# A change to a kernel

A Trainium2 kernel in raw Bass for eight cores. Each change is traced through the code before it is run; then its result is given, and at the end why.

## The inputs

From the reference program:

~~~python
kernel_name = 'mk_seq_postln_d1_jaxref_1024_f1c22a'
~~~

The reference program's inputs, by name, type and shape, before any split over the cores:

~~~text
L0_attn_src: float32 [2, 8192, 1024]
L0_attn_ln1_g: float32 [1024]
L0_attn_ln1_b: float32 [1024]
L0_attn_ln2_g: float32 [1024]
L0_attn_ln2_b: float32 [1024]
L0_attn_W1: float32 [1024, 4096]
L0_attn_b1: float32 [4096]
L0_attn_W2: float32 [4096, 1024]
L0_attn_b2: float32 [1024]
L0_ffn_Wg: float32 [8, 1024]
L0_ffn_bg: float32 [8]
L0_ffn_w1: float32 [8, 2048, 1024]
L0_ffn_w2: float32 [8, 1024, 1024]
~~~

## The kernel

This version passes the check below. Parts that the changes do not touch are left out, as marked.

~~~python
# ... lines 1 to 3 stand in the diff
import concourse.bass as bass
import concourse.mybir as mybir
from concourse.bass_utils import run_bass_kernel_spmd
F32 = mybir.dt.float32
BF16 = mybir.dt.bfloat16
U32 = mybir.dt.uint32
I32 = mybir.dt.int32
AF = mybir.ActivationFunctionType
ALU = mybir.AluOpType
# ... lines 13 to 18 left out
D = 1024
NT = 16
FC = 8
# ... lines 22 to 26 left out
CH = 4
CT = 512
DFF = 4096
NE = 8
EPS = 1e-5
SHIFT = 80.0
CAP = 640
HALF = CAP // 2
NST = CAP // 128
FAR = 65536.0
OB = TOK - CAP
NPAIR = CH * NP
NPRO = 11
NW1 = 5
# ... lines 41 to 46 stand in the diff
UNITS = (((3, 0, 4),), ((4, 0, 4),), ((1, 0, 2), (6, 2, 2)), ((2, 0, 3), (0, 0, 1)), ((7, 3, 1), (5, 1, 3)))
NU = len(UNITS)
WHERE = {}
for _u, _parts in enumerate(UNITS):
    _c = 0
    for _kt, _j0, _n in _parts:
        for _i in range(_n):
            WHERE[(_kt, _j0 + _i)] = (_u, _c)
# ... lines 55 to 61 stand in the diff
    return FFN0 + 64 * c + 32 + 8 * j + 4 * nb + q
def pair_slot(i):
    if i < NPRO:
        return NU * i
    c, p = divmod(i, NP)
# ... lines 67 to 77 left out
def halves_of(t):
    c, j = divmod(t, 4)
    return 5 + j if c == 0 else 8 * c + 2 * j + 2
_first = [NU * 9 - 1 + 4 * t if t < 4 else FFN0 + 64 * (t // 4 - 1) + 44 + 4 * (t % 4) for t in range(NT)]
_second = [FFN0 + 64 * (t // 4) + ((52, 56, 66, 76), (40, 48, 64, 74), (40, 48, 64, 74), (40, 48, 56, 64))[t // 4][t % 4]
           for t in range(NT)]
DIRECT = (0, 1, *range(NT - 4, NT))
NORM1 = [{_first[t] + s: t for t in range(NT)} for s in range(4)]
# ... lines 86 to 93 stand in the diff
    return TURNS[i - 1][1:] if i else None
LOAD_K, LOAD_V = {}, {}
# ... lines 96 to 115 left out
class Core:
# ... lines 117 to 139 left out
        self.xs = dt("xs", [NE * CAP, D], BF16, kind="Internal").ap()
        self.os = dt("os", [NE * CAP, D], BF16, kind="Internal").ap()
# ... lines 142 to 149 left out
    def memory(self):
        nc = self.nc
        self.at = (nc.sbuf_base + 31) // 32 * 32
        def put(name, shape, dtype, at=None):
            size = 4 if dtype in (F32, U32, I32) else 2
            for n in shape[1:]:
                size *= n
            if at is None:
                at = self.at
                self.at += (size + 31) // 32 * 32
            return nc.alloc_sbuf_tensor_at(name, shape, dtype, offset=at)
        self.idb = put("idb", [128, 128], BF16)
# ... lines 162 to 164 left out
        self.ones = put("ones", [128, 128], BF16)
        self.bgr = put("bgr", [128, NE], F32)
        self.lgt = put("lgt", [128, 2, NE], F32)
        self.v8 = put("v8", [128, 2, NE], F32)
        self.i8 = put("i8", [128, NE], U32)
        self.ek = put("ek", [128, NT, 2], F32)
        self.wts = put("wts", [128, NT, 2], F32)
        self.wmain = put("wmain", [128, NT, 2], F32)
        self.row = put("row", [128, NT, 2], F32)
# ... lines 174 to 176 left out
        self.macc = put("macc", [128, NE], BF16)
# ... lines 178 to 180 left out
        self.cnt8 = put("cnt8", [128, 32], I32)
        self.ovs = put("ovs", [128, 3, NT * 2], F32)
        self.ovi = put("ovi", [128, NT * 2], U32)
        self.stats = put("stats", [128, NT, 2], F32)
        self.inv = put("inv", [128, NT], F32)
# ... lines 186 to 191 stand in the diff
        self.w2s = put("w2s", [128, 32, D], BF16)
        hid = self.at
# ... lines 194 to 201 left out
        rows = self.at
# ... lines 203 to 213 left out
        self.xr = put("xr", [128, 2, D], F32, rows - 8192)
# ... lines 215 to 217 left out
        self.vtp = put("vtp", [128, 3, 8 * VW], BF16, tiles + 8 * 4096)
        self.e1 = (put("e1a", [128, FC, 2048], BF16, ring), put("e1b", [128, FC, 2048], BF16, arena))
# ... lines 220 to 225 stand in the diff
        end = self.at
        self.at = hid
        self.xt = put("xt", [128, 2, FC, CAP], BF16)
        self.a = put("a", [128, FC, CAP], BF16)
# ... lines 230 to 234 left out
        self.at = bf
        self.sg = put("sg", [128, 3, HALF], BF16)
# ... lines 237 to 239 left out
        self.at = end
# ... lines 241 to 254 left out
    def values(self, i):
        if i < NPRO:
            return self.vtp, i % 3, self.d_v[i % 3], 16 * (i // 3 + 1)
# ... lines 258 to 264 stand in the diff
    def banks(self):
        nc = self.nc
        def banks(*wanted):
            with ExitStack() as ctx:
                return [ctx.enter_context(nc.psum_tensor(n, [128, c], d)) for n, c, d in wanted]
        self.pyt, self.ps0, self.ps1, self.pv, self.pl = banks(
            ("pyt", 1024, BF16), ("ps0", 1024, F32), ("ps1", 1024, F32), ("pv", 1024, F32), ("pl", 512, F32))
        self.ps = (self.ps0, self.ps1)
        found = banks(("pyt_f", 1024, BF16), ("ps_f", 1024, F32), ("pr0", 512, F32), ("pr1", 512, F32))
        self.pr = found[2:4]
        self.plg, self.ppo = self.pl[:, 0:8], self.pl[:, 8:16]
        six = [(f"p{n}{i}", 512, F32) for i in range(3) for n in "gu"]
# ... lines 277 to 282 stand in the diff
        self.ovq = [sem(f"ovq{i}") for i in range(4)]
        self.ov_read = sem("ovr")
# ... lines 285 to 290 left out
        self.downed = sem("downed")
# ... lines 292 to 294 left out
        self.counted = sem("counted")
        self.turned = sem("turned")
        self.gated = sem("gated")
        self.expert_out = sem("expert_out")
# ... lines 299 to 304 left out
        self.second_weight = sem("second_weight")
        self.turn_even = sem("turn_even")
        self.silued = sem("silued")
        self.out_left = sem("out_left")
# ... lines 309 to 319 left out
        self.z_done = sem("z_done")
# ... lines 321 to 329 left out
        self.routed = sem("routed")
        self.counts = sem("counts")
        self.split = sem("split")
        self.turn_odd = sem("turn_odd")
        self.acted = sem("acted")
        self.out_right = sem("out_right")
# ... lines 336 to 341 stand in the diff
        self.scale_step = sem("scale_step")
        self.d_msk, self.d_idb, self.d_gc, self.d_back = sem("d_msk"), sem("d_idb"), sem("d_gc"), sem("d_back")
        self.d_small, self.d_wg, self.d_zero = sem("d_small"), sem("d_wg"), sem("d_zero")
        self.d_x = [sem(f"d_x{c}") for c in range(CH)]
        self.d_k = [sem(f"d_k{i}") for i in range(6)]
        self.d_v = [sem(f"d_v{i}") for i in range(5)]
        self.d_w2 = [[sem(f"d_w2{nb}{q}") for q in range(2)] for nb in range(2)]
# ... lines 349 to 353 left out
        self.d_scat = [[sem(f"d_sc{r}{k}") for k in range(2)] for r in range(2)]
        self.d_e = [[sem(f"d_e{b}_{g}") for g in range(FC // 2 + 1)] for b in range(2)]
        self.d_row = [sem(f"d_row{i}") for i in range(4)]
        self.d_os = [sem(f"d_os{i}") for i in range(NOB)]
# ... lines 358 to 366 left out
def tensor_front(k):
    pe = k.nc.tensor
    for s in range(SLOTS):
        if s in SCORES:
# ... lines 371 to 375 left out
            if i >= NPRO:
                ps = k.ps0
                pe.wait_ge(k.exped, n)
            else:
                ps = k.ps[n % 2]
# ... lines 381 to 383 left out
            for kt, j0, nb in UNITS[u]:
                for h in range(2):
                    r = slice(64 * h, 64 * h + 64)
                    ins = pe.matmul(ps[:, 512 * h + 128 * col:512 * h + 128 * (col + nb)],
# ... lines 388 to 393 left out
        if FFN0 <= s < FFN1:
            c, q = divmod(s - FFN0, 64)
            if q < 32:
# ... lines 397 to 408 left out
                for kc in range(FC):
                    ins = pe.matmul(k.pr[q % 2][:], w1[:, 128 * kc:128 * kc + 128], k.yt[:, kc, :],
                                    start=(kc == 0), stop=(kc == FC - 1))
                ins.then_inc(k.upped, 1)
            else:
                d, q = (q - 32) // 4, q % 4
                j, nb = half_tile(c, d)
# ... lines 416 to 422 left out
                for jc in range(8 * q, 8 * q + 8):
                    if d == 0 and jc == 31:
                        pe.wait_ge(k.hidden, 32 * c + 32)
                    ins = pe.matmul(k.pr[d % 2][:], k.h[:, jc, 128 * j:128 * j + 128],
                                    k.w2s[:, jc, 512 * nb:512 * nb + 512], start=(jc == 0), stop=(jc == 31))
                if q == 3:
                    ins.then_inc(k.downed, 1)
        if s in VALUES:
            i, tiles = VALUES[s]
            vt, at, loaded, count = k.values(i)
            for j in tiles:
# ... lines 434 to 440 left out
                for h in range(2):
                    for d in range(5):
                        u, col = WHERE[(j + d, j)]
                        e, place, _ = k.exps(NU * i + u)
                        ins = pe.matmul(
# ... lines 446 to 449 left out
                if j == 3:
                    ins.then_inc(k.valued, 1)
# ... lines 452 to 457 left out
        t = UTURN.get(s)
        if t is not None:
            pe.wait_ge(k.u_cast, t + 1)
            tensor_turn(k, pe, s, 1, k.ub[:, t % 2, :]).then_inc(k.u_turned, 1)
        t = SCORE.get(s)
        if t is not None:
            if t == 0:
                pe.wait_ge(k.d_wg, 16)
            else:
                pe.wait_ge(k.routed, NR * (t - 1) + 10)
            pe.wait_ge(k.u_ready, t + 1)
            for kc in range(FC):
                ins = pe.matmul(k.plg, k.uT[:, 128 * kc:128 * kc + 128], k.WgT[:, kc, :],
                                start=(kc == 0), stop=(kc == FC - 1))
            ins.then_inc(k.logits, 1)
        t = COUNT.get(s)
        if t is not None:
# ... lines 475 to 484 stand in the diff
    for kc in range(FC):
        ins = pe.transpose(k.pyt[:, 128 * kc:128 * kc + 128], rows[:, 128 * kc:128 * kc + 128], k.idb[:])
    return ins
def tile_rows(st):
# ... lines 489 to 494 stand in the diff
def turned_cols(k, e, st):
    b, at = e % 2, tile_cols(st)
# ... lines 497 to 503 stand in the diff
    if n > 1:
# ... lines 505 to 560 stand in the diff
                    if st == 2:
                        ins = pe.matmul(k.pob[nb][:].shape_from_register(third), rows, w2.shape_from_register(third),
                                        start=(jc == 0), stop=(jc == FC - 1))
# ... lines 564 to 575 stand in the diff
    act.wait_ge(k.set, 1)
    for s in range(SLOTS):
        if FFN0 < s <= FFN1 and (s - 1 - FFN0) % 64 < 32:
            c, m = divmod(s - 1 - FFN0, 64)
# ... lines 580 to 585 left out
        if s in SCORES:
# ... lines 587 to 590 left out
            if i >= NPRO:
                if n - 8 >= NU * NPRO:
                    act.wait_ge(k.valued, (n - 8) // NU + 1)
                ps = k.ps0
            else:
                if i >= 2:
                    act.wait_ge(k.valued, i - 1)
                ps = k.ps[n % 2]
            act.activation(e[:, place, :], ps[:], AF.Exp, bias=k.shiftc[:, 0:1], scale=1.0).then_inc(k.exped, 1)
# ... lines 600 to 606 left out
        if t is not None:
            act.wait_ge(k.u_turned, t + 1)
            act.activation(k.uT[:], k.pyt[:], AF.Copy, bias=0.0, scale=1.0).then_inc(k.u_ready, 1)
        t = CAST.get(s)
        if t is not None:
# ... lines 612 to 614 left out
            act.activation(k.yb[:], k.x(t), AF.Copy, bias=0.0, scale=1.0).then_inc(k.y_cast, 1)
        t = UCAST.get(s)
        if t is not None:
# ... lines 618 to 620 left out
            if t >= 2:
                act.wait_ge(k.d_scat[t % 2][0], 16 * (t // 2))
# ... lines 623 to 649 stand in the diff
            act.activation(k.out_tile(n)[:, 0:512], k.pob[0][:], AF.Copy, bias=0.0, scale=1.0).then_inc(k.out_left, 1)
            if e == NE - 1:
                act.wait_ge(k.expert_out, 2 * n + 2)
                act.activation(k.out_tile(n)[:, 512:1024], k.pob[1][:], AF.Copy, bias=0.0, scale=1.0
# ... lines 654 to 667 stand in the diff
    for s in range(SLOTS):
        if FFN0 < s <= FFN1 and (s - 1 - FFN0) % 64 >= 32 and (s - FFN0) % 4 == 0:
            c, d = (s - 1 - FFN0) // 64, ((s - 1 - FFN0) % 64 - 32) // 4
            j, nb = half_tile(c, d)
            t = 4 * c + j
            v.wait_ge(k.downed, 8 * c + d + 1)
            v.wait_ge(k.d_b2[t % 4], 16 * (t // 4 + 1))
            z = k.x0s[:, t % RT, 512 * nb:512 * nb + 512]
            v.tensor_add(z, z, k.pr[d % 2][:]).then_inc(k.z_done, 1)
# ... lines 677 to 681 left out
            v.memset(k.ub[:, 1, :], 0.0).then_inc(k.zeroed, 1)
# ... lines 683 to 688 stand in the diff
    v.max(k.v8[0:1, 0, :], k.pl[0:1, 0:8]).then_inc(k.counts, 1)
    v.wait_ge(k.counts, 2)
    v.tensor_copy(k.cnt8[0:1, 8:9], k.v8[0:1, 0, 0:1]).then_inc(k.counts, 1)
    v.tensor_scalar(cols, n, 0.5, 0.75, ALU.mult, ALU.add).then_inc(k.counts, 1)
    v.tensor_scalar(third, n, -512.0, 512.0, ALU.add, ALU.mult).then_inc(k.counts, 1)
# ... lines 694 to 699 stand in the diff
    e0, row = 1024 * place, 1024 * ring
    if u == 2:
        ap = bass.AP(e, e0 + 128, [[row, 128], [512, 2], [1, 256]])
        mk = bass.AP(k.msk, 0, [[256, 128], [0, 2], [1, 256]])
    elif u in (0, 1):
        ap = bass.AP(e, e0 + (384 if u == 0 else 0), [[row, 128], [512, 2], [1, 128]])
# ... lines 706 to 711 left out
def vector_take(k, v, i):
# ... lines 713 to 727 left out
    parts = ((0, 2), (2, 2)) if c == 2 else ((0, 4),)
# ... lines 729 to 825 left out
def vector_place(k, v, t):
# ... lines 827 to 834 left out
    v.wait_ge(k.routed, n + 11)
    for q in range(2):
        v.scalar_tensor_tensor(k.rsm[:, 1 + q, :], k.mk[:, q, :], 1.0, rs, ALU.mult, ALU.mult,
                               accum_out=k.row[:, t, q:q + 1]).then_inc(k.routed, 1)
    v.wait_ge(k.routed, n + 13)
    v.tensor_copy(k.rowi[:, t, :], k.row[:, t, :]).then_inc(k.routed, 1)
    v.wait_ge(k.second_weight, t + 1)
    v.tensor_scalar_add(k.wden[:], k.wts[:, t, 1:2], 1.0).then_inc(k.routed, 1)
    v.wait_ge(k.routed, n + 15)
    v.reciprocal(k.wts[:, t, 0:1], k.wden[:]).then_inc(k.routed, 1)
    v.wait_ge(k.routed, n + 16)
    v.tensor_mul(k.wts[:, t, 1:2], k.wts[:, t, 1:2], k.wts[:, t, 0:1]).then_inc(k.routed, 1)
    v.wait_ge(k.routed, n + 17)
    v.scalar_tensor_tensor(k.wmain[:, t, :], k.row[:, t, :], 0.5 * FAR, k.wts[:, t, :], ALU.is_lt, ALU.mult
                           ).then_inc(k.routed, 1)
def vector_split(k, v):
# ... lines 851 to 853 left out
    v.tensor_single_scalar(r, flat(k.ek), float(NE - 1), ALU.is_equal).then_inc(k.split, 1)
    v.wait_ge(k.split, 1)
    v.scalar_tensor_tensor(q, r, FAR, flat(k.row), ALU.mult, ALU.add).then_inc(k.split, 1)
# ... lines 857 to 863 left out
    v.tensor_scalar(r, r, -FAR, FAR, ALU.mult, ALU.add).then_inc(k.split, 1)
    v.wait_ge(k.split, 7)
    v.tensor_add(r, r, flat(k.row)).then_inc(k.split, 1)
    v.wait_ge(k.split, 8)
    v.tensor_tensor(half(0, 0), half(0, 0), half(0, 1), ALU.min).then_inc(k.split, 1)
    v.wait_ge(k.split, 9)
# ... lines 870 to 896 stand in the diff
                v.tensor_copy(k.out_tile(n)[:, 512:1024], k.pob[1][:]).then_inc(k.out_right, 1)
    while row < 2 * NT:
        vector_sum(k, v, row)
        row += 1
    for g, (t0, t1) in enumerate(GROUPS):
        for t in range(t0, t1):
            x = k.u(t)
            v.wait_ge(k.d_og[t // 2], 96)
            v.scalar_tensor_tensor(x, k.og[:, t, :], k.wlast[:, t:t + 1], x, ALU.mult, ALU.add,
                                   accum_out=k.stats[:, t, 0:1]).then_inc(k.total, 1)
            for q in FINISHED.get(t, ()):
# ... lines 908 to 916 stand in the diff
    x = k.u(t)
# ... lines 918 to 922 left out
    v.scalar_tensor_tensor(x, k.og[:, i % NOG, :], k.wmain[:, t, q:q + 1], x, ALU.mult, ALU.add).then_inc(k.summed, 1)
def vector_finish(k, v, t):
    if t in BY_VECTOR:
        x = k.u(t)
        v.wait_ge(k.scale_step, 4 * group_of(t) + 4)
        v.tensor_scalar(x, x, k.inv[:, t:t + 1], k.shift[:, t:t + 1], ALU.mult, ALU.add).then_inc(k.done_vector, 1)
# ... lines 929 to 934 left out
def scalar_end(k):
    act = k.nc.scalar
    for g, (t0, t1) in enumerate(GROUPS):
        for t in range(t0, t1):
# ... lines 939 to 941 left out
            for q in FINISHED.get(t, ()):
                scalar_finish(k, act, q)
def scalar_finish(k, act, t):
    if t in BY_SCALAR:
        x = k.u(t)
        act.wait_ge(k.scale_step, 4 * group_of(t) + 4)
        act.activation(x, x, AF.Identity, bias=k.shift[:, t:t + 1], scale=k.inv[:, t:t + 1]).then_inc(k.done_scalar, 1)
# ... lines 949 to 954 stand in the diff
            load_v(k, g, i)
    for s in range(SLOTS):
        if FFN0 < s <= FFN1 and (s - 1 - FFN0) % 64 < (32 if s > up_slot(CH - 1, 0) else 32 - NW1):
            c, m = divmod(s - 1 - FFN0, 64)
            n = 32 * c + m
            ahead = NW1 if n + NW1 < 32 * (CH - 1) + NW1 else NW1 + NW1E
            if n + ahead < 32 * CH:
# ... lines 962 to 990 left out
        if p is not None:
            nb, jc = p // 8, 4 * (p % 8)
            g.dma_start(out=k.w2s[:, jc:jc + 4, 512 * nb:512 * nb + 512], in_=bass.AP(
                k.W2p.tensor, jc // 8 * 128 * 8192 + jc % 8 * 1024 + 512 * nb, [[8192, 128], [1024, 4], [1, 512]])
                ).then_inc(k.d_w2[nb][jc // 16], 16)
        if s == FFN0:
            g.dma_start(out=k.WgT[:], in_=k.Wg).then_inc(k.d_wg, 16)
        if s == up_slot(CH - 1, 31) + 1:
            g.wait_ge(k.upped, 32 * CH)
# ... lines 1000 to 1003 left out
        if s == _second[NT - 1] + _late[4] + 1:
            g.wait_ge(k.x_added, len(DIRECT))
# ... lines 1006 to 1017 left out
        t = PLACE.get(s)
        if t is not None:
            if t == 0:
                g.wait_ge(k.d_zero, 64)
            g.wait_ge(k.routed, NR * t + 14)
# ... lines 1023 to 1028 stand in the diff
            gpsimd_inverse(k, g, t, 2, k.var2, k.inv2)
        t = XADD.get(s)
        if t is not None and t not in DIRECT:
            g.wait_ge(k.add2, t + 1)
            g.dma_start(out=k.x(t), in_=bass.AP(k.x0.tensor, 128 * t * D, [[D, 128], [1, D]]), accum_op=ALU.add
                        ).then_inc(k.d_xa[t % 2], 16)
        t = SPREAD3.get(s)
# ... lines 1036 to 1038 left out
def gpsimd_inverse(k, g, t, at, var, inv):
# ... lines 1040 to 1042 left out
    g.tensor_tensor(k.inv[:, t:t + 1], va, k.half[:, 0:1], ALU.pow).then_inc(inv, 1)
def load_k(k, g, i):
    c, p = divmod(i, NP)
    kq, at, loaded, _ = k.keys(i)
# ... lines 1047 to 1050 left out
    vt, at, loaded, _ = k.values(i)
# ... lines 1052 to 1056 left out
def load_block(k, g, e, b):
    out, in_ = k.block(e, b)
    g.dma_start(out=out, in_=in_).then_inc(k.d_e[e % 2][b // 2], 16)
def scatter(k, g, table, rows, data, last):
    return g.indirect_dma_start(out=table, out_offset=bass.IndirectOffsetOnAxis(ap=rows, axis=0), in_=data,
                                in_offset=None, bounds_check=k.last_row[last], oob_is_err=False)
def gather(k, g, out, table, rows, last):
    return g.indirect_dma_start(out=out, out_offset=None, in_=table,
                                in_offset=bass.IndirectOffsetOnAxis(ap=rows, axis=0),
# ... lines 1066 to 1079 stand in the diff
            g.wait_ge(k.turned, NST * NE)
            for t in range(4, SPILL):
                g.dma_start(out=k.u(t), in_=spilled(k, t)).then_inc(k.d_back, 16)
# ... lines 1083 to 1089 stand in the diff
    for q in range(NOB):
        g.wait_ge(k.d_os[q], 16 * len(range(q, NST * NE, NOB)))
    for i, (t0, t1) in enumerate(GROUPS):
# ... lines 1093 to 1096 left out
def gpsimd_sums(k, g):
    for q in range(NOB):
        g.wait_ge(k.d_os[q], 16 * len(range(q, NST * (NE - 1), NOB)))
    g.wait_ge(k.split, 10)
    for i in range(2 * NT):
# ... lines 1102 to 1108 stand in the diff
def gather_last(k, g, t):
    gather(k, g, k.og[:, t, :], k.os, k.rowlast[:, t:t + 1], NE * CAP - 1).then_inc(k.d_og[t // 2], 16)
def gpsimd_scales(k, g, i, t0, t1):
# ... lines 1112 to 1114 left out
    g.tensor_scalar(k.var4[:, 0:n], col(1), 1.0 / D ** 3, EPS, ALU.mult, ALU.add).then_inc(k.scale_step, 1)
    g.tensor_scalar_mul(k.shift[:, t0:t1], col(0), -1.0 / D).then_inc(k.scale_step, 1)
    g.wait_ge(k.scale_step, 4 * i + 1)
    g.tensor_tensor(k.inv[:, t0:t1], k.var4[:, 0:n], k.half[:, 0:n], ALU.pow).then_inc(k.scale_step, 1)
    g.wait_ge(k.scale_step, 4 * i + 3)
    g.tensor_mul(k.shift[:, t0:t1], k.shift[:, t0:t1], k.inv[:, t0:t1]).then_inc(k.scale_step, 1)
def sync_front(k):
    sp = k.nc.sync
    row = lambda src: bass.AP(src.tensor, 0, [[0, 128], [1, D]])
    sp.dma_start(out=k.msk[:], in_=k.mski).then_inc(k.d_msk, 16)
    for t in range(4):
        load_x(k, sp, t)
    sp.dma_start(out=k.idb[:], in_=k.idbi).then_inc(k.d_idb, 16)
    sp.dma_start(out=k.rows1[:, 0, :], in_=row(k.g1)).then_inc(k.d_gc, 16)
    sp.dma_start(out=k.rows1[:, 1, :], in_=row(k.c1)).then_inc(k.d_gc, 16)
    sp.dma_start(out=k.b1s[:], in_=k.b1).then_inc(k.d_small, 16)
    sp.dma_start(out=k.tri[:], in_=k.trii).then_inc(k.d_small, 16)
    sp.dma_start(out=k.rt8[:], in_=bass.AP(k.rtab.tensor, 0, [[0, 128], [8, 3], [1, 8]])).then_inc(k.d_small, 16)
    sp.dma_start(out=k.bgr[:], in_=bass.AP(k.bgi.tensor, 0, [[0, 128], [1, NE]])).then_inc(k.d_small, 16)
    for s in range(SLOTS):
# ... lines 1135 to 1142 left out
        if s == up_slot(0, 31):
            sp.wait_ge(k.d_gc, 32)
            sp.dma_start(out=k.rows2[:, 0, :], in_=row(k.g2)).then_inc(k.d_gc, 16)
            sp.dma_start(out=k.rows2[:, 1, :], in_=row(k.c2)).then_inc(k.d_gc, 16)
# ... lines 1147 to 1164 left out
        t = XADD.get(s - 1)
        if t in DIRECT:
            if t < 2:
                sp.wait_ge(k.x_added, t + 1)
                load_x(k, sp, t + 8)
# ... lines 1170 to 1175 stand in the diff
def spilled(k, t):
    return bass.AP(k.us.tensor, 128 * t * D, [[D, 128], [1, D]])
def load_x(k, sp, t):
    sp.dma_start(out=k.x(t), in_=bass.AP(k.x0.tensor, 128 * t * D, [[D, 128], [1, D]])
                 ).then_inc(k.d_x[t // 4], 16)
def sync_experts(k):
    sp = k.nc.sync
# ... lines 1183 to 1201 stand in the diff
        if t in BY_VECTOR:
            sp.wait_ge(k.done_vector, BY_VECTOR.index(t) + 1)
        else:
            sp.wait_ge(k.done_scalar, BY_SCALAR.index(t) + 1)
        sp.dma_start(out=bass.AP(k.out.tensor, 128 * t * D, [[D, 128], [1, D]]), in_=k.u(t)
                     ).then_inc(k.d_out, 16)
# ... lines 1208 to 1210 left out
def over_tables_vector(k):
# ... lines 1212 to 1214 left out
    v.memset(k.xt[:, 0, 0, 0:CAP], 0.0).then_inc(k.ovV, 1)
    v.memset(k.xt[:, 0, 1, 0:CAP], 0.0).then_inc(k.ovV, 1)
    v.tensor_single_scalar(f, flat(k.row), 0.5 * FAR, ALU.is_ge).then_inc(k.ovV, 1)
    v.wait_ge(k.ovV, 3)
    v.scalar_tensor_tensor(o[:, 1, :], f, -FAR, flat(k.row), ALU.mult, ALU.add).then_inc(k.ovV, 1)
    v.wait_ge(k.ovV, 4)
    v.scalar_tensor_tensor(o[:, 1, :], flat(k.ek), float(OB - CAP), o[:, 1, :], ALU.mult, ALU.add).then_inc(k.ovV, 1)
    v.tensor_scalar(o[:, 2, :], f, -FAR, FAR - CAP, ALU.mult, ALU.add).then_inc(k.ovV, 1)
# ... lines 1223 to 1226 left out
    v.tensor_mul(o[:, 2, :], f, flat(k.wts)).then_inc(k.ovV, 1)
    for t in range(NT):
        if t >= 3:
            v.wait_ge(k.ov_scattered, 32 * (t - 2))
        if t == 0:
            v.wait_ge(k.ov_read, 16 * SPILL)
# ... lines 1233 to 1238 stand in the diff
    for n in range(2 * NE):
        if n >= 4:
            sp.wait_ge(k.ovq[n % 4], 16 * (n // 4))
        table = (k.xso, k.oso)[n // NE]
        sp.dma_start(out=bass.AP(table.tensor, n % NE * OB * D, [[11 * D, 128], [D, 11], [1, D]]),
                     in_=bass.AP(k.xt, 0, [[2 * FC * CAP, 128], [0, 11], [1, D]])).then_inc(k.ovq[n % 4], 16)
# ... lines 1245 to 1276 left out
    sp = k.nc.sync
    for st in range(tiles):
        sp.dma_start(out=over_rows(k, st), in_=bass.AP(k.xso.tensor, (base + 128 * st) * D, [[D, 128], [1, D]])
                     ).then_inc(k.ovq[0], 16)
    for st in range(tiles):
        sp.wait_ge(k.ovS, tiles + units + st + 1)
        sp.wait_ge(k.ovV, units + st + 1)
        sp.dma_start(out=bass.AP(k.oso.tensor, (base + 128 * st) * D, [[D, 128], [1, D]]), in_=k.osb[:, st % 3, :]
                     ).then_inc(k.ovq[1 + st % 3], 16)
    for q in range(min(tiles, 3)):
        sp.wait_ge(k.ovq[1 + q], 16 * len(range(q, tiles, 3)))
def over_expert_tensor(k, e, r, n, units, tiles):
# ... lines 1289 to 1291 left out
    for st in range(tiles):
        if st >= 2:
            pe.wait_ge(k.ovS, st - 1)
        for kc in range(FC):
            rows = bass.AP(k.xt, FC * CAP + D * st + 128 * kc, [[2 * FC * CAP, 128], [1, 128]])
            ins = pe.transpose(k.px[st % 2][:, 128 * kc:128 * kc + 128], rows, k.idb[:])
        ins.then_inc(k.ovT, 1)
    pe.wait_ge(k.ovS, tiles)
    for u in range(units):
# ... lines 1301 to 1303 left out
        for hu, ps in enumerate(k.pgu[u % 3]):
            for kc in range(FC):
                at = 256 * kc + 128 * hu
                ins = pe.matmul(ps[:, 0:n], k.e1[b][:, g, at:at + 128], k.xt[:, 0, kc, n * h:n * h + n],
# ... lines 1308 to 1310 left out
    for st in range(tiles):
# ... lines 1312 to 1314 left out
        for nb in range(2):
            for jc in range(FC):
                ins = pe.matmul(k.pob[nb][:], k.a[:, jc, 128 * st:128 * st + 128],
# ... lines 1318 to 1321 left out
    for st in range(tiles):
# ... lines 1323 to 1331 left out
    for st in range(tiles):
# ... lines 1333 to 1342 left out
    for st in range(tiles):
# ... lines 1344 to 1357 left out
    sp = k.nc.sync
    sp.wait_ge(k.ovV, 4 * SPILL)
    for t in range(SPILL):
        sp.dma_start(out=spilled(k, t), in_=k.u(t)).then_inc(k.ovq[0], 16)
# ... lines 1362 to 1429 left out
def _core_inputs(core, inputs, shared=None):
# ... lines 1431 to 1485 left out
~~~

## The check

Each version is built for the chip and then run in the instruction-level simulator with its race detector on. The run must end, and the outputs must be finite and agree with the reference within bounds. A version can fail by a data race, a semaphore race, a deadlock, NaN or inf, wrong values, a read of memory that it has not written, or a refusal by the build. The simulator fills memory that was never written with NaN and refuses most reads of bytes that still belong to an earlier tile.

## Change 1, to the kernel above

~~~diff
--- before.py
+++ after.py
@@ -1,3 +1,4 @@
+import math
 import numpy as np
 import ml_dtypes
 from contextlib import ExitStack
@@ -41,6 +42,10 @@
 NW1E = 8
 NOG = 16
 NOB = 5
+LATE = 14
+BASE = 512
+EARLY = 4
+UNITS0 = 24
 NR = 18
 RT = 10
 SPILL = NT - RT
@@ -55,7 +60,8 @@
             _c += 1
 FFN0 = 64
 FFN1 = FFN0 + 64 * CH
-SLOTS = FFN1 + 18
+ROWS0 = FFN1 + 3
+SLOTS = ROWS0 + 22
 def up_slot(c, m):
     return FFN0 + 64 * c + m
 def down_slot(c, j, nb, q):
@@ -86,8 +92,14 @@
 B2_ADD = {(_first[t] + 5 if t >= 4 else up_slot(0, 24 + 2 * t)): t for t in range(NT)}
 CAST, TURN = [{_first[t] + s: t for t in range(NT)} for s in (5, 7)]
 _early, _late = (0, 1, 2, 3, 4, 11, 12, 13, 14, 17, 19, 20, 22, 23), (0, 1, 2, 3, 4, 5, 6, 7, 8, 10, 12, 13, 15, 16)
-NORM2 = [{_second[t] + (late if t in DIRECT else early): t for t in range(NT)} for early, late in zip(_early, _late)]
+_quick = (0, 1, 2, 3, 4, 5, 6, 7, 8, 9, 11, 12, 13, 14)
+NORM2 = [{_second[t] + (quick if t == LATE - 1 else late if t in DIRECT else early): t for t in range(NT)}
+         for early, late, quick in zip(_early, _late, _quick)]
 SUMS2, SPREAD2, MUL2, ADD2, XADD, SUMS3, SPREAD3, UNIT, UCAST, UTURN, SCORE, RANK, COUNT, PLACE = NORM2
+BUMP = {_second[LATE - 1] + _quick[13] + 1: 0}
+ROWS_EARLY = {ROWS0: (0, 1), ROWS0 + 1: (2,), ROWS0 + 2: (3,)}
+UNIT_EARLY = {ROWS0 + 1 + u: u for u in range(16)}
+OUT_EARLY = {ROWS0 + 17 + n: n for n in range(EARLY)}
 TURNS = sorted([(s, 0, t) for s, t in TURN.items()] + [(s, 1, t) for s, t in UTURN.items()])
 def turned_before(slot, kind):
     i = next(i for i, (s, q, _) in enumerate(TURNS) if s == slot and q == kind)
@@ -186,6 +198,9 @@
         self.bn6 = put("bn6", [128, 6, 12], F32)
         self.var = put("var", [128, 6], F32)
         self.half = put("half", [128, 4], F32)
+        self.ebase = put("ebase", [128, 1], F32)
+        self.gap = put("gap", [128, 2], F32)
+        self.bump = put("bump", [128, 2], F32)
         self.shiftc = put("shiftc", [128, 1], F32)
         self.warm = put("warm", [128, 1], F32)
         arena = self.at
@@ -220,6 +235,9 @@
         self.e2 = (put("e2a", [128, FC, D], BF16, ring + 32768), put("e2b", [128, FC, D], BF16, arena + 32768))
         self.u4 = put("u4", [128, 4, D], F32, arena + 49152)
         self.u2 = put("u2", [128, 2, D], F32, rows)
+        self.xe = put("xe", [128, EARLY, D], BF16, arena + 49152)
+        self.osbe = put("osbe", [128, EARLY - 1, D], BF16, arena + 57344)
+        self.sge = put("sge", [128, 3, 256], BF16, arena + 63488)
         self.xrow = put("xrow", [128, 4, D], BF16, rows)
         self.og = put("og", [128, NOG, D], BF16, ring)
         self.sq = put("sq", [128, NT, D], BF16, arena)
@@ -258,7 +276,11 @@
         i -= NPRO
         return self.vt, i % 2, self.d_v[3 + i % 2], 16 * (i // 2 + 1)
     def out_tile(self, n):
+        if n < EARLY:
+            return self.osbe[:, n, :] if n < EARLY - 1 else self.xe[:, 0, :]
         return self.osb1[:, 0, :] if n % NOB == 4 else self.osb[:, n % NOB, :]
+    def row_tile(self, n):
+        return self.xe[:, n, :] if n < EARLY else self.xrow[:, n % 4, :]
     def w1(self, n):
         p = W1_AT[n][0]
         return self.w1s[:, p, :] if p < NW1 else self.w1e[:, p - NW1, :]
@@ -277,6 +299,13 @@
         found = banks(*six, ("pob0", 512, F32), ("pob1", 512, F32))
         self.pgu, self.pob = [found[2 * i:2 * i + 2] for i in range(3)], found[6:8]
         self.px = banks(*[(n + "_x", c, d) for n, c, d in six], ("px0", 1024, BF16), ("px1", 1024, BF16))[6:8]
+        found = banks(("pyt_e", 512, F32), ("pe2g", 512, F32), ("pe0g", 512, F32), ("pe0u", 512, F32), ("pe1g", 512, F32),
+                      ("pe1u", 512, F32), ("pe2u", 512, F32))
+        self.pge = (found[2:4], found[4:6], (found[1], found[6]))
+        self.poe = found[4:6]
+        found = banks(("pyt_t", 512, F32), ("pxe0", 1024, BF16), *[(n + "_t", c, d) for n, c, d in six[:4]], ("pxe1", 1024, BF16))
+        self.pxe = (found[1], found[6])
+        self.pbump = self.pl[:, 16:24]
     def semaphores(self):
         sem = self.nc.alloc_semaphore
         self.ovT, self.ovV, self.ovS = sem("ovT"), sem("ovV"), sem("ovS")
@@ -336,6 +365,8 @@
         self.summed = sem("summed")
         self.total = sem("total")
         self.done_vector = sem("done_vector")
+        self.ebased, self.second_gap = sem("ebased"), sem("second_gap")
+        self.counted0, self.bumped = sem("counted0"), sem("bumped")
         self.var1, self.inv1 = sem("var1"), sem("inv1")
         self.var2, self.inv2 = sem("var2"), sem("inv2")
         self.var3, self.inv3 = sem("var3"), sem("inv3")
@@ -475,10 +506,56 @@
             if t == 0:
                 pe.wait_ge(k.d_small, 64)
             pe.wait_ge(k.routed, NR * t + 7)
+            if t == LATE:
+                pe.wait_ge(k.bumped, 3)
             pe.matmul(k.ppo, k.tri[:], k.mbf[:], start=True, stop=False)
             pe.matmul(k.ppo, k.ones[:], k.macc[:], start=False, stop=True).then_inc(k.placed, 1)
-    pe.wait_ge(k.routed, NR * NT)
-    pe.matmul(k.plg, k.ones[:], k.macc[:], start=True, stop=True).then_inc(k.counted, 1)
+        if s in BUMP:
+            pe.wait_ge(k.routed, NR * (LATE - 1) + 8)
+            pe.matmul(k.pbump, k.ones[:], k.macc[:], start=True, stop=True).then_inc(k.counted0, 1)
+        if s in UNIT_EARLY:
+            tensor_unit0(k, pe, UNIT_EARLY[s])
+        for n in ROWS_EARLY.get(s, ()):
+            tensor_rows(k, pe, n)
+        if s in OUT_EARLY:
+            tensor_out0(k, pe, OUT_EARLY[s])
+        if s == ROWS0 + 16:
+            pe.wait_ge(k.routed, NR * NT)
+            pe.matmul(k.plg, k.ones[:], k.macc[:], start=True, stop=True).then_inc(k.counted, 1)
+def tensor_unit0(k, pe, u):
+    h, g = divmod(u, FC)
+    if u == 0:
+        pe.wait_ge(k.z_done, 8 * CH)
+    if g == 0:
+        pe.wait_ge(k.turn_even, h + 1)
+        pe.wait_ge(k.turn_odd, h + 1)
+    if u == 2:
+        pe.wait_ge(k.turn_even, 2)
+        pe.wait_ge(k.turn_odd, 2)
+    if h == 0:
+        pe.wait_ge(k.d_e[0][g // 2], 32)
+    if u >= 3:
+        pe.wait_ge(k.acted, u - 2)
+    for hu, ps in enumerate(k.pge[u % 3]):
+        for kc in range(FC):
+            at = 256 * kc + 128 * hu
+            ins = pe.matmul(ps[:, 0:256], k.e1[0][:, g, at:at + 128], k.xt[:, 0, kc, HALF * h:HALF * h + 256],
+                            start=(kc == 0), stop=(kc == FC - 1))
+    ins.then_inc(k.gated, 1)
+def tensor_out0(k, pe, n):
+    st = ORDER0[n]
+    if n == 0:
+        pe.wait_ge(k.d_e[0][FC // 2], 32)
+        pe.wait_ge(k.acted, 14)
+    if n == 2:
+        pe.wait_ge(k.acted, 16)
+    for nb in range(2):
+        if n:
+            pe.wait_ge(k.out_right if nb else k.out_left, n)
+        for jc in range(FC):
+            ins = pe.matmul(k.poe[nb][:], k.a[:, jc, 128 * st:128 * st + 128], k.e2[0][:, jc, 512 * nb:512 * nb + 512],
+                            start=(jc == 0), stop=(jc == FC - 1))
+        ins.then_inc(k.expert_out, 1)
 def tensor_turn(k, pe, slot, kind, rows):
     if before := turned_before(slot, kind):
         pe.wait_ge((k.y_ready, k.u_ready)[before[0]], before[1] + 1)
@@ -489,6 +566,12 @@
     return ((0, 2), (256, 2), (512, 1), (1, 2), (257, 2))[st]
 def tile_cols(st):
     return (0, 128, None, HALF, HALF + 128)[st]
+ORDER0 = (0, 1, 3, 4, 2)
+def expert_tile(n):
+    e, st = divmod(n, NST)
+    return (e, st) if e else (e, ORDER0[st])
+def units_before(e):
+    return UNITS0 + 16 * (e - 1) if e else 0
 def table_tile(table, e, st):
     row, step = tile_rows(st)
     return bass.AP(table.tensor, (CAP * e + row) * D, [[step * D, 128], [1, D]])
@@ -497,7 +580,7 @@
     if at is None:
         return ((k.xt[:, b, :, 256:HALF], 0, 2, 64), (k.xt[:, b, :, HALF + 256:CAP], 1, 2, 64))
     return ((k.xt[:, b, :, at:at + 128], 0, 1, 128),)
-TURNED_AT = [{1: 3, 3: 4, **{5 + 2 * i: 5 + i for i in range(NST)}}]
+TURNED_AT = [{17: 5, 18: 6, 20: 7, 21: 8, 23: 9}]
 TURNED_AT += [{2 + 3 * i: NST * e + NST + i for i in range(NST)} for e in range(1, NE - 1)] + [{}]
 def wait_turned(k, engine, n):
     engine.wait_ge(k.turn_even, (n + 1) // 2)
@@ -505,56 +588,51 @@
         engine.wait_ge(k.turn_odd, n // 2)
 def tensor_experts(k):
     pe = k.nc.tensor
-    for n in range(3):
-        tensor_rows(k, pe, n)
     pe.wait_ge(k.counts, 7)
     filled, third = pe.shape_register(0), pe.shape_register(1)
     n_half, n_third = pe.alloc_register("n_half"), pe.alloc_register("n_third")
+    tensor_late0(k, pe)
     for e in range(NE):
         b = e % 2
-        pe.reg_load(n_half, k.cnt8[0:1, 16 + e:17 + e])
-        pe.move_shape([filled], [[(1, n_half)]])
-        for h in range(2):
-            if e == 0:
-                wait_turned(k, pe, 5 if h else 3)
-            elif h == 0:
+        if e:
+            pe.reg_load(n_half, k.cnt8[0:1, 16 + e:17 + e])
+            pe.move_shape([filled], [[(1, n_half)]])
+        for h in range(2 if e else 0):
+            if h == 0:
                 wait_turned(k, pe, NST * (e + 1))
             for g in range(FC):
-                u = 16 * e + 8 * h + g
+                u = units_before(e) + 8 * h + g
                 if h == 0:
                     pe.wait_ge(k.d_e[b][g // 2], 32 * (e // 2 + 1))
-                if u >= 3:
-                    pe.wait_ge(k.acted, u - 2)
+                pe.wait_ge(k.acted, u - 2)
                 for hu, ps in enumerate(k.pgu[u % 3]):
                     for kc in range(FC):
                         at = 256 * kc + 128 * hu
                         x = k.xt[:, b, kc, HALF * h:HALF * h + HALF]
-                        if u < 3:
+                        if u < UNITS0 + 3:
                             ins = pe.matmul(ps[:, 0:HALF], k.e1[b][:, g, at:at + 128], x,
                                             start=(kc == 0), stop=(kc == FC - 1))
                         else:
                             ins = pe.matmul(ps[:, 0:HALF].shape_from_register(filled), k.e1[b][:, g, at:at + 128],
                                             x.shape_from_register(filled), start=(kc == 0), stop=(kc == FC - 1))
                 ins.then_inc(k.gated, 1)
-                if u % 16 in TURNED_AT[e]:
-                    if e:
-                        pe.wait_ge(k.out_left, NST * e)
-                        pe.wait_ge(k.out_right, NST * e)
-                    tensor_rows(k, pe, TURNED_AT[e][u % 16])
+                if 8 * h + g in TURNED_AT[e]:
+                    pe.wait_ge(k.out_left, NST * e)
+                    pe.wait_ge(k.out_right, NST * e)
+                    tensor_rows(k, pe, TURNED_AT[e][8 * h + g])
         pe.reg_load(n_third, k.cnt8[0:1, 24 + e:25 + e])
         pe.move_shape([third], [[(1, n_third)]])
-        for st in range(NST):
-            n = NST * e + st
-            if st == 0:
+        for st in range(NST) if e else (2,):
+            n = NST * e + st if e else EARLY
+            if st == 0 or e == 0:
                 pe.wait_ge(k.d_e[b][FC // 2], 32 * (e // 2 + 1))
-                pe.wait_ge(k.acted, 16 * e + 8)
+                pe.wait_ge(k.acted, units_before(e) + 8)
                 if e + 1 < NE:
                     wait_turned(k, pe, NST * (e + 2))
             if st == 2:
-                pe.wait_ge(k.acted, 16 * e + 16)
+                pe.wait_ge(k.acted, units_before(e + 1))
             for nb in range(2):
-                if n:
-                    pe.wait_ge(k.out_right if nb else k.out_left, n)
+                pe.wait_ge(k.out_right if nb else k.out_left, n)
                 for jc in range(FC):
                     w2 = k.e2[b][:, jc, 512 * nb:512 * nb + 512]
                     rows = k.a[:, jc, 128 * st:128 * st + 128]
@@ -564,12 +642,31 @@
                     else:
                         ins = pe.matmul(k.pob[nb][:], rows, w2, start=(jc == 0), stop=(jc == FC - 1))
                 ins.then_inc(k.expert_out, 1)
+def tensor_late0(k, pe):
+    pe.wait_ge(k.out_left, EARLY)
+    pe.wait_ge(k.out_right, EARLY)
+    pe.wait_ge(k.acted, 16)
+    tensor_rows(k, pe, EARLY)
+    wait_turned(k, pe, NST)
+    for g in range(FC):
+        u = 16 + g
+        pe.wait_ge(k.acted, u - 2)
+        for hu, ps in enumerate(k.pgu[u % 3]):
+            for kc in range(FC):
+                at = 256 * kc + 128 * hu
+                ins = pe.matmul(bass.AP(ps, 0, [[512, 128], [64, 2], [1, 64]]), k.e1[0][:, g, at:at + 128],
+                                bass.AP(k.xt, CAP * kc + 256, [[2 * FC * CAP, 128], [HALF, 2], [1, 64]]),
+                                start=(kc == 0), stop=(kc == FC - 1))
+        ins.then_inc(k.gated, 1)
+        if u in TURNED_AT[0]:
+            tensor_rows(k, pe, TURNED_AT[0][u])
 def tensor_rows(k, pe, n):
     pe.wait_ge(k.d_row[n % 4], 16 * (n // 4 + 1))
     if n >= 2:
         pe.wait_ge(k.turn_odd if n % 2 else k.turn_even, n // 2)
+    out, rows = (k.pxe if n < EARLY else k.px)[n % 2], k.row_tile(n)
     for kc in range(FC):
-        ins = pe.transpose(k.px[n % 2][:, 128 * kc:128 * kc + 128], k.xrow[:, n % 4, 128 * kc:128 * kc + 128], k.idb[:])
+        ins = pe.transpose(out[:, 128 * kc:128 * kc + 128], rows[:, 128 * kc:128 * kc + 128], k.idb[:])
     ins.then_inc(k.turned, 1)
 def scalar_front(k):
     act = k.nc.scalar
@@ -623,27 +720,40 @@
                 act.wait_ge(k.d_scat[t % 2][1], 16 * (t // 2))
                 act.wait_ge(k.u_turned, t - 1)
             act.activation(k.ub[:, t % 2, :], k.x(t), AF.Copy, bias=0.0, scale=1.0).then_inc(k.u_cast, 1)
+        if s == ROWS0:
+            act.activation(k.warm[:], k.shiftc[:], AF.Silu, bias=0.0, scale=1.0)
+        for n in ROWS_EARLY.get(s, ()):
+            if n % 2 == 0:
+                scalar_rows(k, act, n)
+        u = UNIT_EARLY.get(s - 1)
+        if u is not None:
+            act.wait_ge(k.gated, u + 1)
+            if u >= 3:
+                act.wait_ge(k.acted, u - 2)
+            act.activation(k.sge[:, u % 3, :], k.pge[u % 3][0][:, 0:256], AF.Silu, bias=0.0, scale=1.0).then_inc(k.silued, 1)
+        n = OUT_EARLY.get(s - 1)
+        if n is not None:
+            act.wait_ge(k.expert_out, 2 * n + 1)
+            act.activation(k.out_tile(n)[:, 0:512], k.poe[0][:], AF.Copy, bias=0.0, scale=1.0).then_inc(k.out_left, 1)
         t = RANK.get(s)
-        if t is not None:
+        if t is not None and t < LATE:
             act.wait_ge(k.routed, NR * t + 2)
             act.activation(k.wts[:, t, 1:2], k.v8[:, t % 2, 0:1], AF.Exp, bias=k.v8[:, t % 2, 1:2], scale=-1.0
                            ).then_inc(k.second_weight, 1)
 def scalar_experts(k):
     act = k.nc.scalar
-    act.activation(k.warm[:], k.shiftc[:], AF.Silu, bias=0.0, scale=1.0)
-    scalar_rows(k, act, 0)
-    scalar_rows(k, act, 2)
+    scalar_rows(k, act, EARLY)
     for e in range(NE):
-        for u in range(16 * e, 16 * e + 16):
+        for u in range(units_before(e) if e else 16, units_before(e + 1)):
             act.wait_ge(k.gated, u + 1)
-            if u >= 3:
-                act.wait_ge(k.acted, u - 2)
-            act.activation(k.sg[:, u % 3, :], k.pgu[u % 3][0][:, 0:HALF], AF.Silu, bias=0.0, scale=1.0
+            act.wait_ge(k.acted, u - 2)
+            cols = HALF if e else 128
+            act.activation(k.sg[:, u % 3, 0:cols], k.pgu[u % 3][0][:, 0:cols], AF.Silu, bias=0.0, scale=1.0
                            ).then_inc(k.silued, 1)
-            n = TURNED_AT[e].get(u % 16, 1)
+            n = TURNED_AT[e].get(u - units_before(e), 1)
             if n % 2 == 0:
                 scalar_rows(k, act, n)
-        for n in range(NST * e, NST * e + NST):
+        for n in range(NST * e if e else EARLY, NST * e + NST):
             act.wait_ge(k.expert_out, 2 * n + 1)
             if n >= NOB:
                 act.wait_ge(k.d_os[n % NOB], 16 * (n // NOB))
@@ -654,14 +764,15 @@
                                ).then_inc(k.out_right, 1)
 def scalar_rows(k, act, n):
     act.wait_ge(k.turned, n + 1)
-    parts = turned_cols(k, *divmod(n, NST))
+    parts = turned_cols(k, *expert_tile(n))
     for out, at, step, cols in parts:
-        ins = act.activation(out, bass.AP(k.px[0], at, [[1024, 128], [128, FC], [step, cols]]), AF.Copy, bias=0.0, scale=1.0)
+        ins = act.activation(out, bass.AP((k.pxe if n < EARLY else k.px)[0], at, [[1024, 128], [128, FC], [step, cols]]), AF.Copy, bias=0.0, scale=1.0)
     ins.then_inc(k.turn_even, 1)
 def vector_front(k):
     v = k.nc.vector
     v.memset(k.shiftc[:], -SHIFT).then_inc(k.set, 1)
     v.memset(k.ones[:], 1.0).then_inc(k.set, 1)
+    v.memset(k.ebase[:], math.e).then_inc(k.ebased, 1)
     v.memset(k.half[:], -0.5).then_inc(k.set, 1)
     v.memset(k.macc[:], 0.0).then_inc(k.set, 1)
     v.wait_ge(k.d_msk, 16)
@@ -683,6 +794,21 @@
         vector_norm1(k, v, s)
         vector_norm2(k, v, s)
         vector_route(k, v, s)
+        if s in BUMP:
+            vector_bump(k, v)
+        for n in ROWS_EARLY.get(s, ()):
+            if n % 2:
+                vector_rows(k, v, n)
+        u = UNIT_EARLY.get(s - 1)
+        if u is not None:
+            h, g = divmod(u, FC)
+            at = 384 if h else 0
+            v.wait_ge(k.silued, u + 1)
+            v.tensor_mul(k.a[:, g, at:at + 256], k.sge[:, u % 3, :], k.pge[u % 3][1][:, 0:256]).then_inc(k.acted, 1)
+        n = OUT_EARLY.get(s - 1)
+        if n is not None:
+            v.wait_ge(k.expert_out, 2 * n + 2)
+            v.tensor_copy(k.out_tile(n)[:, 512:1024], k.poe[1][:]).then_inc(k.out_right, 1)
     v.wait_ge(k.counted, 1)
     n, cols, third = k.lgt[0:1, 0, :], k.lgt[0:1, 1, :], k.mk[0:1, 0, :]
     v.tensor_copy(n, k.pl[0:1, 0:8]).then_inc(k.counts, 1)
@@ -694,6 +820,13 @@
     v.wait_ge(k.counts, 5)
     v.tensor_scalar(k.cnt8[0:1, 24:32], third, 512.0, 1.0, ALU.min, ALU.max).then_inc(k.counts, 1)
     v.tensor_scalar(k.cnt8[0:1, 16:24], cols, float(HALF), 1.0, ALU.min, ALU.max).then_inc(k.counts, 1)
+def vector_bump(k, v):
+    m, ind, gap = k.macc[:, 0:1], k.bump[:, 0:1], k.gap[:, 0:1]
+    v.wait_ge(k.counted0, 1)
+    v.tensor_scalar(ind, k.pbump[:, 0:1], float(BASE), None, ALU.is_lt).then_inc(k.bumped, 1)
+    v.tensor_scalar(gap, m, -1.0, BASE / 128.0, ALU.mult, ALU.add).then_inc(k.bumped, 1)
+    v.wait_ge(k.bumped, 2)
+    v.scalar_tensor_tensor(m, gap, ind, m, ALU.mult, ALU.add).then_inc(k.bumped, 1)
 def vector_mask(k, v, i, u):
     n = NU * i + u
     e, place, ring = k.exps(n)
@@ -870,27 +1003,33 @@
     v.tensor_copy(k.rowlast[:], half(0, 0)).then_inc(k.split, 1)
 def vector_experts(k):
     v = k.nc.vector
-    vector_rows(k, v, 1)
+    row = 0
+    for u in range(16, UNITS0):
+        v.wait_ge(k.silued, u + 1)
+        v.tensor_mul(bass.AP(k.a, CAP * (u - 16) + 256, [[FC * CAP, 128], [1, 2], [2, 64]]),
+                     bass.AP(k.sg, HALF * (u % 3), [[3 * HALF, 128], [64, 2], [1, 64]]),
+                     bass.AP(k.pgu[u % 3][1], 0, [[512, 128], [64, 2], [1, 64]])).then_inc(k.acted, 1)
+        if u in TURNED_AT[0] and TURNED_AT[0][u] % 2:
+            vector_rows(k, v, TURNED_AT[0][u])
     vector_split(k, v)
-    row = 0
     for e in range(NE):
-        for u in range(16 * e, 16 * e + 16):
+        for u in range(units_before(e) if e else UNITS0, units_before(e + 1)):
             v.wait_ge(k.silued, u + 1)
-            if e and u == 16 * e:
+            if u == units_before(e):
                 v.wait_ge(k.expert_out, 2 * NST * e)
-            h, g = divmod(u % 16, FC)
+            h, g = divmod(u - units_before(e), FC)
             for at, step, c0, c1 in ((384 if h else 0, 1, 0, 256), (256 + h, 2, 256, HALF)):
                 ins = v.tensor_mul(bass.AP(k.a, CAP * g + at, [[FC * CAP, 128], [step, c1 - c0]]),
                                    k.sg[:, u % 3, c0:c1], k.pgu[u % 3][1][:, c0:c1])
             ins.then_inc(k.acted, 1)
-            n = TURNED_AT[e].get(u % 16, 0)
+            n = TURNED_AT[e].get(u - units_before(e), 0)
             if n % 2:
                 vector_rows(k, v, n)
             if e == NE - 1:
                 vector_sum(k, v, row)
                 row += 1
         if e < NE - 1:
-            for n in range(NST * e, NST * e + NST):
+            for n in range(NST * e if e else EARLY, NST * e + NST):
                 v.wait_ge(k.expert_out, 2 * n + 2)
                 if n >= NOB:
                     v.wait_ge(k.d_os[n % NOB], 16 * (n // NOB))
@@ -908,9 +1047,9 @@
                 vector_finish(k, v, q)
 def vector_rows(k, v, n):
     v.wait_ge(k.turned, n + 1)
-    parts = turned_cols(k, *divmod(n, NST))
+    parts = turned_cols(k, *expert_tile(n))
     for out, at, step, cols in parts:
-        ins = v.tensor_copy(out, bass.AP(k.px[1], at, [[1024, 128], [128, FC], [step, cols]]))
+        ins = v.tensor_copy(out, bass.AP((k.pxe if n < EARLY else k.px)[1], at, [[1024, 128], [128, FC], [step, cols]]))
     ins.then_inc(k.turn_odd, 1)
 def vector_sum(k, v, i):
     t, q = divmod(i, 2)
@@ -949,6 +1088,7 @@
 def gpsimd_front(k):
     g = k.nc.gpsimd
     g.wait_ge(k.set, 4)
+    g.wait_ge(k.ebased, 1)
     for i in range(3):
         load_k(k, g, i)
         if i < 2:
@@ -1023,6 +1163,15 @@
             for q in range(2):
                 scatter(k, g, k.xs, k.rowi[:, t, q:q + 1], k.ub[:, t % 2, :], NE * CAP - 1
                         ).then_inc(k.d_scat[t % 2][q], 16)
+        t = RANK.get(s)
+        if t is not None and t >= LATE:
+            gap = k.gap[:, t % 2:t % 2 + 1]
+            if t == LATE:
+                g.wait_ge(k.bumped, 3)
+            g.wait_ge(k.routed, NR * t + 2)
+            g.tensor_sub(gap, k.v8[:, t % 2, 1:2], k.v8[:, t % 2, 0:1]).then_inc(k.second_gap, 1)
+            g.wait_ge(k.second_gap, t - LATE + 1)
+            g.tensor_tensor(k.wts[:, t, 1:2], k.ebase[:], gap, ALU.pow).then_inc(k.second_weight, 1)
         t = SPREAD2.get(s)
         if t is not None:
             g.wait_ge(k.spread2, t + 1)
@@ -1066,14 +1215,18 @@
                                 bounds_check=k.last_row[last], oob_is_err=False)
 def gpsimd_experts(k):
     g = k.nc.gpsimd
-    for st in range(4):
-        g.wait_ge(k.d_row[st], 16)
+    g.wait_ge(k.downed, 8 * CH)
+    for r in range(2):
+        for q in range(2):
+            g.wait_ge(k.d_scat[r][q], 16 * (NT // 2))
     for b in range(FC + 2):
         load_block(k, g, 1, b)
     for e in range(NE):
         if e == NE - 1:
             gpsimd_sums(k, g)
         if e == 1:
+            for n in range(EARLY):
+                g.wait_ge(k.d_os[n], 16)
             for t in range(4):
                 g.dma_start(out=k.u(t), in_=spilled(k, t)).then_inc(k.d_back, 16)
         if e == NE - 2:
@@ -1083,7 +1236,7 @@
         if e + 2 < NE:
             for b in range(FC + 2):
                 if b < FC:
-                    g.wait_ge(k.gated, 16 * e + 9 + b)
+                    g.wait_ge(k.gated, units_before(e + 1) - FC + b + 1)
                 if b == FC:
                     g.wait_ge(k.expert_out, 2 * NST * (e + 1))
                 load_block(k, g, e + 2, b)
@@ -1102,7 +1255,7 @@
         if i >= NOG:
             g.wait_ge(k.summed, i - NOG + 1)
         if 2 <= i <= 15:
-            g.wait_ge(k.gated, 16 * (NE - 1) + 2 * i // 3)
+            g.wait_ge(k.gated, units_before(NE - 1) + 2 * i // 3)
         n = (NE - 1) * CAP
         gather(k, g, k.og[:, i % NOG, :], k.os[0:n, :], k.rowi[:, i // 2, i % 2:i % 2 + 1], n - 1
                ).then_inc(k.d_og[i // 2 % 8], 16)
@@ -1170,6 +1323,14 @@
             elif t < NT - 2:
                 sp.wait_ge(k.x_added, t - NT + 7)
                 load_xr(k, sp, t + 2)
+    for r in range(2):
+        for q in range(2):
+            sp.wait_ge(k.d_scat[r][q], 16 * (LATE // 2))
+    sp.wait_ge(k.downed, 8 * CH)
+    for n in range(EARLY):
+        sync_rows(k, sp, n)
+    for n in range(EARLY):
+        sync_out(k, sp, n)
 def load_xr(k, sp, t):
     sp.dma_start(out=k.added(t)[0], in_=bass.AP(k.x0.tensor, 128 * t * D, [[D, 128], [1, D]])
                  ).then_inc(k.d_xr[t % 2], 16)
@@ -1183,19 +1344,21 @@
     for r in range(2):
         for q in range(2):
             sp.wait_ge(k.d_scat[r][q], 16 * (NT // 2))
-    for n in range(4):
+    for n in range(EARLY, EARLY + 4):
         sync_rows(k, sp, n)
     for e in range(NE):
-        for n in range(NST * (e + 1) + 4 if e else 4, min(NST * (e + 2) + 4, NST * NE)):
+        for n in range(NST * (e + 1) + 4 if e else EARLY + 4, min(NST * (e + 2) + 4, NST * NE)):
             sync_rows(k, sp, n)
-        for n in range(NST * e, NST * e + NST):
-            sp.wait_ge(k.out_left, n + 1)
-            sp.wait_ge(k.out_right, n + 1)
-            sp.dma_start(out=table_tile(k.os, e, n % NST), in_=k.out_tile(n)).then_inc(k.d_os[n % NOB], 16)
+        for n in range(NST * e if e else EARLY, NST * e + NST):
+            sync_out(k, sp, n)
+def sync_out(k, sp, n):
+    sp.wait_ge(k.out_left, n + 1)
+    sp.wait_ge(k.out_right, n + 1)
+    sp.dma_start(out=table_tile(k.os, *expert_tile(n)), in_=k.out_tile(n)).then_inc(k.d_os[n % NOB], 16)
 def sync_rows(k, sp, n):
-    if n >= 4:
+    if n >= EARLY + 4:
         sp.wait_ge(k.turned, n - 3)
-    sp.dma_start(out=k.xrow[:, n % 4, :], in_=table_tile(k.xs, *divmod(n, NST))).then_inc(k.d_row[n % 4], 16)
+    sp.dma_start(out=k.row_tile(n), in_=table_tile(k.xs, *expert_tile(n))).then_inc(k.d_row[n % 4], 16)
 def sync_end(k):
     sp = k.nc.sync
     for t in range(NT):
@@ -1233,6 +1396,8 @@
         v.tensor_copy(k.osb[:, t % 3, :], k.u(t)).then_inc(k.ovV, 1)
 def over_tables_sync(k):
     sp = k.nc.sync
+    for n in range(EARLY):
+        sp.wait_ge(k.d_os[n], 16)
     for t in range(SPILL):
         sp.dma_start(out=k.u(t), in_=spilled(k, t)).then_inc(k.ov_read, 16)
     sp.wait_ge(k.ovV, 2)
~~~

### Trace

1. Hunks in order.
- Constants LATE=14, BASE=512, EARLY=4, UNITS0=24. ROWS0=FFN1+3, SLOTS=ROWS0+22.
- `_quick` offsets for tile 13; BUMP, ROWS_EARLY, UNIT_EARLY, OUT_EARLY slot maps.
- SBUF: `ebase`, `gap`, `bump` (96 bytes); aliases `xe`, `osbe`, `sge` in the arena; `out_tile`, `row_tile`.
- PSUM aliases `pge`, `poe`, `pxe`, `pbump`; semaphores `ebased`, `second_gap`, `counted0`, `bumped`.
- Tensor: bump matmul, early units, rows and outputs; `tensor_late0`; renumbered units.
- Scalar, Vector: matching early work; the second weights of tiles 14 and 15 leave Scalar.
- GpSimd: pow for those weights, new waits before loads. Sync: early rows and outputs, `ORDER0`. Overflow path: `d_os` waits.

2. Slots. `_quick[13]`=14 and `_second[13]`=FFN1-16, so PLACE(13)=FFN1-2 and BUMP=FFN1-1. Tile 14 starts at FFN1-8 with late offsets: UNIT FFN1-1, UCAST FFN1, UTURN FFN1+2, SCORE FFN1+4, RANK FFN1+5, COUNT FFN1+7, PLACE FFN1+8. Tile 15 places at FFN1+16. Early units run at ROWS0+1..+16 and outputs at ROWS0+17..+20; the `s - 1` handlers reach ROWS0+21, the last slot.

3. Arena. `xe` is +49152..57344, `osbe` to 63488, `sge` to 65024. The arena begins where `w2s` (65536 bytes) does. Sync waits `sp.wait_ge(k.downed, 8 * CH)` before filling `xe`, and `e1b`/`e2b` end at 49152. `u4` overlaps these, and GpSimd waits `d_os[0..3]` before refilling it. `out_tile(3)` is `xe[:, 0, :]`, already transposed. These overlaps close.

4. PSUM map. `pxe0` is bank 1 and `pxe1` bank 6; `pge` is banks (2,3), (4,5), (1,6); `poe` is 4,5. Unit 0 waits `z_done` 32, which frees bank 3. Unit 2 reuses banks 1 and 6 after `turn_even` 2 and `turn_odd` 2, so rows 2 and 3 are out. Output 0 reuses banks 4,5 after `acted` 14, and the last user there is unit 13. Unit 17 in `tensor_late0` takes banks 4,5 after `out_left` and `out_right` 4. In order.

5. Data flow of expert 0. Rows n=0,1 fill columns 0..255, n=2,3 columns 320..575. h=0 needs turns 1 and 1, h=1 needs 2 and 2: `h + 1`. Output n=2 is st 3, columns 384..511, written by h=1, and waits `acted` 16. Late units read columns 256..319 and 576..639, and Vector interleaves them to 256+h+2j, as the normal path does.

6. Do late tokens stay out of rows 0..511? If the sum is below 512, each partition of `macc` becomes m+(4-m)=4, sum 512, exact in bf16. COUNT(14) waits `bumped` 3, so expert 0's later positions start at 512. Gaps hold zeros once `d_zero` is in. The early row reads and the scatters of tiles 14 and 15 then touch different rows of `xs`.

7. Second weights. GpSimd forms e^(second-first), the same value as Scalar's Exp. The 15th increment of `second_weight` needs `routed` of tile 14, which Vector issues after its wait for 14 in tile 13, so the two writers of the semaphore are ordered. `gap` column 0 is shared with the bump and guarded by `bumped` 3.

8. Later experts. `units_before(1)`=24; the e=2 load waits `gated` 17+b, i.e. unit 16+b done. For u=24, `acted` 22 covers unit 21, same banks. e=7 starts at 120. `d_row[0]` for n=4 waits 32. The counts fit.

9. Deadlock? At FFN1+4 Tensor issues SCORE(14) before unit 0, so GpSimd's RANK(14) wait can be met. `d_e[0]` loads partly in omitted lines; nothing printed makes a cycle.

10. Bank 7: `pl` holds `plg` columns 0..7, `ppo` 8..15, and now `pbump` 16..23. The PSUM page of the Trainium skill says two engines on the same bank and quadrant collide even at disjoint columns, so ordering must be by bank. Who orders the `pbump` write against Vector's reads of `ppo` for tile 13?

11. The bump issues after `pe.wait_ge(k.routed, NR * (LATE - 1) + 8)`, i.e. 242. Another Tensor writer to this bank, SCORE, waits `NR * (t - 1) + 10`, for tile 14 that is 244. SCORE writes only `plg`, so its wait up to +10 points to bank 7 reads ending there. COUNT issues after +7. Both the `macc` add, which overwrites what the `placed` matmul reads, and the `ppo` read must follow `placed`, and one increment leads to +8. If +8 is the `macc` add, a `ppo` read follows it and overlaps the bump. If +8 is the `ppo` read, the `macc` add is later and races the bump's read of `macc`. The lines 827 to 834 are left out, so which one is unseen; an instruction without its own increment could still cover both.

12. Does another Tensor wait cover it? The down matmuls of FFN1-4..FFN1-1 depend on earlier `z_done`, and the add for their last tile comes at FFN1. No printed wait on Vector after PLACE(13) comes before the bump.

13. Opposite side: Vector reads `k.pbump[:, 0:1]` in `vector_bump`, raising `bumped` to 1. The next Tensor write to bank 7 is SCORE(14), which waits `routed` 244 and `u_ready` 15. `routed` 244 is tile 13's and precedes the bump. `bumped` 3 is waited only at COUNT(14), FFN1+7.

14. Does `u_ready` 15 order it? It follows UTURN(14), then UCAST(14), then UNIT(14) at FFN1-1. In that slot Vector calls `vector_norm2` and `vector_route` before `vector_bump`, so a unit step there precedes the bump read. The rows at ROWS0 need only `d_row`, with n<2 skipping the turn wait, and unit 0's `z_done` 32 comes after SCORE in the same slot. No printed line orders the `pbump` read before the SCORE(14) write. The norm bodies are left out, so a later hand-over there is possible but not shown.

15. Weighing. Arena aliases, early banks, counts and numbering close. Bank 7 does not: the bump matmul is released at +8 where the same bank elsewhere needs +10, and the reader of `pbump` is not waited for by SCORE(14). Both are unordered accesses from Tensor and Vector to one PSUM bank, met before the early units. The forecast is a data race, with doubt from the omitted routing lines.

Verdict before the run: it fails with a data race (chance of passing: 36 in 100).

### Result

The version failed with a data race.

~~~text
PsumBankConflict: PSUM bank conflict (core 0): PE WRITE(pl) and the earlier DVE READ(pl) both use PSUM bank 7, partitions 0-31, and nothing orders them: the earlier instruction is DVE instruction #762 and engine PE is only synchronized with DVE instructions through #761.
Prior Instruction I-8104 : DVE TensorScalarPtr out=[dt.float32@rsm_66_set:[[24, 128], [1, 8]]] in=[dt.float32@pl_set+8:[[512, 128], [1, 8]], 640, 65536] op0=AluOpType.is_ge reverse0=False op1=AluOpType.mult reverse1=False apply_transpose=False is_tensor_scalar_addr=False is_scalar_tensor_tensor=False is_tensor_tensor_scan=False negate_second_output=False  update:S[routed]++1
Current Instruction I-5126 :  PE Matmult out=[dt.float32@pl_set+16:[[512, 128], [1, 8]]] in=[dt.bfloat16@macc_65_set:[[8, 128], [1, 8]], dt.bfloat16@ones_53_set:[[128, 128], [1, 128]]] start_tensor_calc=True stop_tensor_calc=True tile_size=(128, 128) tile_position=(0, 0)  update:S[counted0]++1
~~~

## Trying a fix

Steps 10, 11 and 14 found it. DVE #762 reads `pl+8` in bank 7; the bump's wait, 242, covers only #761, so #762 likely raises 243. Waiting for +11 covers every left-out step; SCORE(14) needs `bumped` against the `pbump` read.

~~~diff
--- before.py
+++ after.py
@@ -497,4 +497,6 @@
             else:
                 pe.wait_ge(k.routed, NR * (t - 1) + 10)
+            if t == LATE:
+                pe.wait_ge(k.bumped, 3)
             pe.wait_ge(k.u_ready, t + 1)
             for kc in range(FC):
@@ -512,5 +514,5 @@
             pe.matmul(k.ppo, k.ones[:], k.macc[:], start=False, stop=True).then_inc(k.placed, 1)
         if s in BUMP:
-            pe.wait_ge(k.routed, NR * (LATE - 1) + 8)
+            pe.wait_ge(k.routed, NR * (LATE - 1) + 11)
             pe.matmul(k.pbump, k.ones[:], k.macc[:], start=True, stop=True).then_inc(k.counted0, 1)
         if s in UNIT_EARLY:
~~~

Vector itself passes `n + 11` before the printed tail of `vector_place`, so the bump matmul then follows every `ppo` read and the `macc` add. `bumped` 3 orders the `pbump` read before SCORE(14). Neither wait closes a cycle: tile 13's routing needs nothing from Tensor after its COUNT, and `vector_bump` needs only `counted0`. The main doubt is a second conflict in banks 1 to 6, where left-out norm lines may still read while early rows begin. Chance of passing: 66 in 100.

The patched version passed the check.

The run bears out the patch as a whole; neither hunk ran alone, so the need for the SCORE(14) wait stays unproven, and the patched version was not run on a chip. It cures the fault and keeps the whole change. Slightly more order than needed is likely: `bumped` 1 already covers the `pbump` read, and SCORE uses +10. Where the `macc` add and any later `ppo` read stand is a guess at left-out lines. COUNT(14)'s wait for `bumped` 3 is now redundant.

## Why change 1 failed

The deciding rule, from the Trainium skill's PSUM page and the message, is that two engines must be ordered by bank and quadrant, not by address. Before the change no `pbump` existed: the next Tensor write to bank 7 after tile 13's count was `SCORE` of tile 14, held by its own `routed` wait.

A chip would be at risk too: on an overlap the page gives `PSUM_COLLISION`, status 1004, and wrong read data.

The trace in hindsight. The forecast of a data race was right. Steps 10 and 11 decided it.

The "only" of step 13 holds if it is read of Tensor: GpSimd also waits for `bumped` 3, at RANK(14). Recounted: 18·13+10 = 244, e=7 starting at unit 24+16·6 = 120, `PLACE(13)` at FFN1-2.

Step 11 rested on left-out lines and kept two cases. The message settles that a `ppo` read follows the wait, as in its first case, though what #761 does is not printed. Its other case, the `macc` add racing, is not shown.

Steps 13 and 14 named a second pair, `SCORE(14)` against the `pbump` read. The patched version orders it through `pe.wait_ge(k.bumped, 3)`; whether it fails alone was not run.

To carry over. When a change puts a new matmul output into spare columns of a PSUM bank already in use, check that its wait covers the last Vector or Scalar access, read or write, to any column of that bank in the quadrants it writes, and that the next Tensor write there waits for the new reader.
